# A change to a kernel

A Trainium2 kernel in raw Bass. Each change is traced through the code before it is run; then its result is given, and at the end why.

## The inputs

From the reference program:

~~~python
kernel_name = 'mk_decoder_postln_d1_seqx_r8_ea30e3'
~~~

The reference program's inputs, by name, type and shape:

~~~text
x: float32 [2, 256, 256]
ctx_2048: float32 [2, 512, 256]
mask_BxS2_ik0: int32 [2, 512]
L0_attn_W_in: float32 [256, 768]
L0_attn_b_in: float32 [768]
L0_attn_W_out: float32 [256, 256]
L0_attn_b_out: float32 [256]
L0_attn_gamma: float32 [256]
L0_attn_beta: float32 [256]
L0_xattn_Wq: float32 [256, 256]
L0_xattn_bq: float32 [256]
L0_xattn_Wk: float32 [256, 256]
L0_xattn_bk: float32 [256]
L0_xattn_Wv: float32 [256, 256]
L0_xattn_bv: float32 [256]
L0_xattn_Wo: float32 [256, 256]
L0_xattn_bo: float32 [256]
L0_xattn_ln_gamma: float32 [256]
L0_xattn_ln_beta: float32 [256]
L0_xattn_residual_scale: float32 []
L0_ffn_gate_w: float32 [704, 256]
L0_ffn_up_w: float32 [704, 256]
L0_ffn_down_w: float32 [256, 704]
L0_ffn_gate_s: float32 [704]
L0_ffn_up_s: float32 [704]
L0_ffn_down_s: float32 [256]
~~~

## The kernel

This version passes the check below. Parts that the changes do not touch are left out, as marked.

~~~python
from contextlib import ExitStack
import numpy as np
import concourse.bass as bass
from concourse import mybir
ALU = mybir.AluOpType
ACT = mybir.ActivationFunctionType
F32 = mybir.dt.float32
BF16 = mybir.dt.bfloat16
I32 = mybir.dt.int32
P = 128
B = 2
S = 256
T = 512
D = 256
ROT = D // 2
DC = D // P
TT = S // P
KT = T // P
NH = 16
HD = D // NH
HG = 4
NG = NH // HG
FC = 6
EPS = 1e-5
SCORE_SCALE = 1.0 / np.sqrt(HD)
E_LOW = float(np.exp(np.float32(-50.0)))
E_HIGH = float(np.exp(np.float32(50.0)))
MASKED = -3.0e38
STEPS = NG * KT
NE = 4
Q_PARTS = (0, 1, 2, 0, 1, 2, 0, 1)
K_PARTS = (0, 0, 0, 1, 1, 1, 2, 2)
C_GAMMA, C_BETA, C_BIN, C_BQ, C_BK, C_GS, C_US, C_RS = 0, 2, 4, 6, 8, 10, 16, 22
NCOL = 23
# ... lines 35 to 42 stand in the diff
        self.before = {}
        count = [0] * 8
        last = {}
        for name, banks in jobs:
# ... lines 47 to 53 left out
def after_weigh(b, s):
    jobs = []
    g = s // KT - 1
    if s % KT == 1 and g >= 0:
        jobs.append(("pvt", b, g))
    if s % KT == 3 and g == 1:
        jobs.append(("ctxt", b, 0))
    if b > 0:
        jobs += {1: [("pvt", b - 1, NG - 1)], 3: [("ctxt", b - 1, 1)], 5: [("delta", b - 1)],
                 13: [("x2t", b - 1)]}.get(s, [])
    return jobs
def plan():
    jobs = [
# ... lines 67 to 77 stand in the diff
        g = s // KT
        if s % KT == 0:
            jobs.append((("pv", b, g), [4 + g % 2]))
        for job in after_weigh(b, s):
            jobs.append((job, [7 if job[0] in ("delta", "x2t") else 6 + job[-1] % 2 if job[0] == "pvt" else 7]))
    jobs += [(("pvt", 1, NG - 1), [6]), (("gate", 0, 0), [0]), (("ctxt", 1, 1), [7]), (("up", 0, 0), [2]),
             (("delta", 1), [6]), (("gate", 0, 1), [1]), (("up", 0, 1), [3]),
             (("gate", 0, 2), [0]), (("up", 0, 2), [2]), (("down", 0, 0), [4]), (("x2t", 1), [7]),
             (("down", 0, 1), [5]),
             (("gate", 1, 0), [1]), (("up", 1, 0), [3]), (("gate", 1, 1), [0]), (("up", 1, 1), [2]),
             (("gate", 1, 2), [1]), (("up", 1, 2), [3]), (("down", 1, 0), [6]), (("down", 1, 1), [7])]
    return Plan(jobs), [name for name, _ in jobs]
PLAN, ORDER = plan()
def decoder_layer(nc, x, ctx_t, mask_cols, cols, rows, rope_cos, rope_sin, w_in, w_out,
                  wq_t, wk_t, wv_t, wo_t, gate_t, up_t, down_t, out):
    with ExitStack() as stack:
        def sb(name, shape, dt=F32):
            return stack.enter_context(nc.sbuf_tensor(name, shape, dt))
        def sem(name):
            return stack.enter_context(nc.semaphore(name))
        def per_batch(name):
            return [sem(f"{name}{b}") for b in range(B)]
        w_in_sb = sb("w_in_sb", [P, DC, 3 * D])
        w_out_sb = sb("w_out_sb", [P, DC, D])
        wq_sb = sb("wq_sb", [P, DC, D])
        wk_sb = sb("wk_sb", [P, DC, D])
        wv_sb = sb("wv_sb", [P, DC, D])
# ... lines 105 to 107 left out
        down_sb = sb("down_sb", [P, FC, D])
        col = sb("col", [P, NCOL])
        row = sb("row", [P, NROW])
# ... lines 111 to 120 left out
        mean_var = sb("mean_var", [P, B, TT, 2])
        var_eps = sb("var_eps", [P, B, TT])
        rstd = sb("rstd", [P, B, TT])
        rstd_rs = sb("rstd_rs", [P, B, TT])
# ... lines 125 to 136 left out
        x1 = sb("x1", [P, B * TT, D])
        x1b = sb("x1b", [P, B * TT, D])
        x1_t = sb("x1_t", [P, DC, B * S])
        ctx_sb = sb("ctx_sb", [P, DC, B * T])
        k_rest = sb("k_rest", [P, DC, T])
        k_part = [sb(f"k_part{i}", [P, DC, T], BF16) for i in range(3)]
        q_rest = sb("q_rest", [P, DC, S])
        q_part = [sb(f"q_part{i}", [P, DC, S], BF16) for i in range(3)]
        k_stack = sb("k_stack", [P, B, NH, T], BF16)
        q_stack = sb("q_stack", [P, B, NH, S], BF16)
# ... lines 147 to 152 left out
        delta = turned[:].rearrange("p t a r -> p t (a r)")
        x2 = x2b[:]
        x2_t = z_t[:]
        silu = k_rest[:].rearrange("p c (a s) -> p c a s", a=2)
        hidden = ctx_sb[:].rearrange("p c (f s) -> p (c f) s", s=S)[:, 0:FC]
        final = z[:]
        ps = stack.enter_context(nc.psum_tensor("ps", [P, 8, 512], F32))
        q_scratch = nc.dram_tensor("q_scratch", (B, 3, HD, NH, S), BF16, kind="Internal").ap()
        k_scratch = nc.dram_tensor("k_scratch", (B, 3, HD, NH, T), BF16, kind="Internal").ap()
        loaded = {n: sem(f"loaded_{n}") for n in
                  ("x0", "x1", "col", "row", "late_row", "cos", "sin", "mask", "ctx0", "ctx1", "wk", "wv", "w_kv", "w_q", "w_out",
                   "wq", "wo", "gate", "up", "down")}
        bank_filled = [sem(f"bank_filled{k}") for k in range(8)]
        bank_taken = [sem(f"bank_taken{k}") for k in range(8)]
        const_ready = sem("const_ready")
        ident_ready = sem("ident_ready")
        mask_ready = sem("mask_ready")
        res_ready = sem("res_ready")
        v_ones = sem("v_ones")
        var_ready = sem("var_ready")
        rstd_ready = sem("rstd_ready")
        dve_step = sem("dve_step")
        pool_step = sem("pool_step")
        z_ready = per_batch("z_ready")
        crossed_ready = per_batch("crossed_ready")
        prod_ready = per_batch("prod_ready")
        norms_ready, pair_ready = per_batch("norms_ready"), per_batch("pair_ready")
        x1_ready, x1b_ready, x2_ready = per_batch("x1_ready"), per_batch("x1b_ready"), per_batch("x2_ready")
        k1_ready, krest_ready = per_batch("k1_ready"), per_batch("krest_ready")
        k2_ready, k3_ready = per_batch("k2_ready"), per_batch("k3_ready")
        q1_ready, qrest_ready = per_batch("q1_ready"), per_batch("qrest_ready")
# ... lines 184 to 192 stand in the diff
            banks, n = PLAN.at[job]
            return bank_filled[banks[0]], n
        def taken(*job):
            banks, n = PLAN.at[job]
            return bank_taken[banks[0]], n
        def bank(*job):
            return PLAN.at[job][0][0]
        def full(*job):
            return bank_filled[bank(*job)], 1
        def take(*job):
            return bank_taken[bank(*job)], 1
        def used(n):
            if n % KT == KT - 1:
                return filled("pv", *divmod(n // KT, NG))
            return weights_used, n - n // KT + 1
        def exp_of(b, s):
            return b * STEPS + s + 1
        block = stack.enter_context(nc.Block())
        @block.sync
        def _(sp):
            def by_chunk(a):
                return a.rearrange("(c p) n -> p c n", p=P)
            def batch(b, n):
                return slice(n * b, n * (b + 1))
            x_v = x.rearrange("(t p) d -> p t d", p=P)
            sp.dma_start(x_sb[:, batch(0, TT)], x_v[:, batch(0, TT)]).then_inc(loaded["x0"], 16)
            sp.dma_start(w_in_sb[:, :, D:], by_chunk(w_in)[:, :, D:]).then_inc(loaded["w_kv"], 16)
            sp.dma_start(x_sb[:, batch(1, TT)], x_v[:, batch(1, TT)]).then_inc(loaded["x1"], 16)
            sp.dma_start(row[:, 0:R_BV], rows[:, 0:R_BV].to_broadcast([P, R_BV])).then_inc(loaded["row"], 16)
            sp.dma_start(cos[:], rope_cos.rearrange("(t p) d -> p t d", p=P)).then_inc(loaded["cos"], 16)
            sp.dma_start(sin[:], rope_sin.rearrange("(t p) d -> p t d", p=P)).then_inc(loaded["sin"], 16)
            sp.dma_start(w_in_sb[:, :, 0:D], by_chunk(w_in)[:, :, 0:D]).then_inc(loaded["w_q"], 16)
            sp.dma_start(w_out_sb[:], by_chunk(w_out)).then_inc(loaded["w_out"], 16)
            sp.dma_start(wk_sb[:], by_chunk(wk_t)).then_inc(loaded["wk"], 16)
            sp.dma_start(ctx_sb[:, :, batch(0, T)], by_chunk(ctx_t)[:, :, batch(0, T)]).then_inc(loaded["ctx0"], 16)
            sp.dma_start(wq_sb[:], by_chunk(wq_t)).then_inc(loaded["wq"], 16)
            sp.dma_start(wv_sb[:], by_chunk(wv_t)).then_inc(loaded["wv"], 16)
            sp.dma_start(row[:, R_BV:], rows[:, R_BV:].to_broadcast([P, NROW - R_BV])).then_inc(loaded["late_row"], 16)
            sp.dma_start(ctx_sb[:, :, batch(1, T)], by_chunk(ctx_t)[:, :, batch(1, T)]).then_inc(loaded["ctx1"], 16)
            sp.dma_start(wo_sb[:], by_chunk(wo_t)).then_inc(loaded["wo"], 16)
            sp.dma_start(gate_sb[:], by_chunk(gate_t)).then_inc(loaded["gate"], 16)
            sp.dma_start(up_sb[:], by_chunk(up_t)).then_inc(loaded["up"], 16)
            sp.dma_start(down_sb[:], by_chunk(down_t)).then_inc(loaded["down"], 16)
            def store_part(scratch, part, i, b, stored_):
# ... lines 237 to 243 stand in the diff
                store_part(q_scratch, q_part, i, b, q_stored)
            def stack_k(b, i):
                n, blocks = K_PARTS.index(i), K_PARTS.count(i)
                sp.wait_ge(k_stored[b][i], 16)
                sp.dma_start(k_stack[HD * n:HD * (n + blocks), b].rearrange("p h t -> p (h t)"),
                             k_scratch[b, i].rearrange("d h t -> d (h t)").unsqueeze(0).to_broadcast(
                                 [blocks, HD, NH * T])).then_inc(k_stacked[b], 16)
# ... lines 251 to 274 stand in the diff
            sp.wait_ge(stored, 16 * B * TT)
        @block.gpsimd
        def _(pool):
            steps = [0]
            def link(ins):
                steps[0] += 1
                ins.then_inc(pool_step, 1)
                pool.wait_ge(pool_step, steps[0])
            nc.gpsimd.memset(power[:], -0.5).then_inc(const_ready, 1)
            link(nc.gpsimd.memset(ident[:], 0.0))
# ... lines 285 to 294 left out
            nc.gpsimd.memset(v_sb[:, 0:KT], 1.0).then_inc(v_ones, 1)
            def cross_terms(b):
                pool.wait_ge(loaded["sin"], 16)
                pool.wait_ge(*taken("kv", b, 0))
                pool.wait_ge(*taken("kv", b, 1))
                if b > 0:
                    pool.wait_ge(prod_ready[b - 1], 2)
                for odd in range(2):
                    for t in range(TT):
                        last = nc.gpsimd.tensor_tensor(
                            crossed[:, t, :, odd::2], kv[:, t, :, 1 - odd:ROT:2],
                            sin[:, t, odd::2].unsqueeze(1).to_broadcast([P, 2, ROT // 2]), ALU.mult)
                last.then_inc(crossed_ready[b], 1)
            def norms(b):
                pool.wait_ge(norms_ready[b], 2 * TT)
                link(nc.gpsimd.tensor_tensor(norm_inv[:, b], norm_sq[:, b], power[:, 0:4].rearrange("p (a c) -> p a c", a=2), ALU.pow))
                nc.gpsimd.tensor_tensor(pair_inv[:, b], norm_inv[:, b, :, 0], norm_inv[:, b, :, 1], ALU.mult).then_inc(pair_ready[b], 1)
# ... lines 312 to 315 left out
            nc.gpsimd.memset(v_sb[:, KT:2 * KT], 1.0).then_inc(v_ones, 1)
            inverse_root(0)
            inverse_root(1)
            pool.wait_ge(loaded["late_row"], 16)
            for b in range(B):
                pool.wait_ge(x1_ready[b], 2)
# ... lines 322 to 327 stand in the diff
                pool.wait_ge(var_ready, uses[0])
                link(nc.gpsimd.tensor_tensor(rstd[:, b, :], var_eps[:, b, :], power[:, 0:TT], ALU.pow))
                nc.gpsimd.tensor_tensor(rstd_rs[:, b, :], rstd[:, b, :],
                                        res2[:, 0:1].to_broadcast([P, TT]), ALU.mult).then_inc(rstd_ready, 1)
# ... lines 332 to 341 left out
        def _(act):
            act.dma_start(col[:], cols).then_inc(loaded["col"], 16)
            act.dma_start(mask_sb[:], mask_cols).then_inc(loaded["mask"], 16)
            def k_first(b, c):
                act.wait_ge(*filled("k", b, c))
                if b > 0:
# ... lines 348 to 359 stand in the diff
                    act.wait_ge(q_stored[b - 1][0], 16)
                for c in range(DC):
                    last = nc.scalar.activation(q_part[0][:, c, :], ps[:, bank("q", b), S * c:S * (c + 1)], ACT.Identity,
                                                bias=col[:, C_BQ + c:C_BQ + c + 1])
                last.then_inc(q1_ready[b], 1)
            def q_second(b):
                act.wait_ge(*taken("q", b))
                if b > 0:
                    act.wait_ge(q_stored[b - 1][1], 16)
                nc.scalar.activation(q_part[1][:], q_rest[:], ACT.Copy).then_inc(q2_ready[b], 1)
            def z_scale(b):
                act.wait_ge(*filled("zt", b))
                for c in range(DC):
                    last = nc.scalar.activation(z_t[:, c, S * b:S * (b + 1)], ps[:, bank("zt", b), S * c:S * (c + 1)],
                                                ACT.Identity, scale=col[:, C_GAMMA + c:C_GAMMA + c + 1],
                                                bias=col[:, C_BETA + c:C_BETA + c + 1])
                last.then_inc(*take("zt", b))
            def square_norms(b, t):
                if b > 0 and t == 0:
                    act.wait_ge(norms_ready[b - 1], 2 * TT)
                act.wait_ge(*taken("kv", b, t))
# ... lines 381 to 383 left out
            def copy_t(job, b, dst):
                act.wait_ge(*filled(job, b))
                nc.scalar.activation(dst[:, :, S * b:S * (b + 1)],
                                     ps[:, bank(job, b), :].rearrange("p (c s) -> p c s", c=DC), ACT.Copy).then_inc(*take(job, b))
            nc.scalar.preload_act_table(ACT.Exp)
            act.wait_ge(loaded["col"], 16)
            z_scale(0)
            square_norms(0, 0)
            z_scale(1)
            square_norms(0, 1)
# ... lines 394 to 410 stand in the diff
                    kt = s % KT
                    e = exp_of(b, s)
                    act.wait_ge(*filled("scores", b, s))
                    if e > NE:
                        act.wait_ge(*used(e - NE - 1))
                    k0 = bank("scores", b, s)
                    nc.scalar.activation(weights[:, (e - 1) % NE], ps[:, k0:k0 + 2, :].rearrange("p a (h s) -> p (a h) s", h=2),
                                         ACT.Exp, scale=SCORE_SCALE,
                                         bias=mask_bias[:, b * KT + kt:b * KT + kt + 1]).then_inc(*take("scores", b, s))
# ... lines 420 to 426 stand in the diff
                pair[0] += 1
                if pair[0] > 2:
                    before = pair[0] - 3
                    act.wait_ge(*taken("up", before // (FC // 2), before % (FC // 2)))
                for i in range(2):
                    last = nc.scalar.activation(silu[:, (pair[0] - 1) % 2, i, :], ps[:, bank("gate", b, m), S * i:S * (i + 1)], ACT.Silu,
                                         scale=col[:, C_GS + 2 * m + i:C_GS + 2 * m + i + 1])
                last.then_inc(*take("gate", b, m))
            for m in range(FC // 2):
                silus(0, m)
            copy_t("x2t", 1, x2_t)
            for m in range(FC // 2):
                silus(1, m)
        @block.vector
        def _(dve):
            steps = [0]
            def link(ins):
                steps[0] += 1
                ins.then_inc(dve_step, 1)
                dve.wait_ge(dve_step, steps[0])
            roots, root_of = [0], [0] * B
            def row_of(start, width=D):
                return row[:, start:start + width].unsqueeze(1).to_broadcast([P, TT, width])
            def moments(b, src, scale=None, eps=EPS, tiles=range(TT)):
                tiles = list(tiles)
                for t in tiles:
                    last = nc.vector.bn_stats(stats[:, b, t, :], src(t))
# ... lines 454 to 458 left out
                nc.vector.tensor_scalar(var_eps[:, b, a:z_], mean_var[:, b, a:z_, 1], 1.0 if scale is None else scale,
                                        eps, ALU.mult, ALU.add).then_inc(var_ready, 1)
                roots[0] += 1
                root_of[b] = roots[0]
            def normalise(b, src, dst, ready, factor=rstd, tiles=range(TT)):
                dve.wait_ge(rstd_ready, root_of[b])
                for t in tiles:
                    nc.vector.tensor_scalar(dst(t), src(t), mean_var[:, b, t, 0:1], factor[:, b, t:t + 1],
                                            ALU.subtract, ALU.mult).then_inc(ready, 1)
# ... lines 468 to 472 left out
            nc.vector.tensor_scalar(mask_bias[:], mask_sb[:], 0.5, MASKED, ALU.is_le, ALU.mult).then_inc(mask_ready, 1)
# ... lines 474 to 476 left out
            nc.vector.tensor_tensor(res2[:, 1:2], res2[:, 0:1], res2[:, 0:1], ALU.mult).then_inc(res_ready, 1)
            dve.wait_ge(loaded["row"], 16)
# ... lines 479 to 482 left out
            def kv_bias(b, t):
# ... lines 484 to 486 left out
                nc.vector.tensor_tensor(kv[:, t].rearrange("p a d -> p (a d)"), ps[:, bank("kv", b, t), :],
                                        row[:, R_BKV:R_BKV + 2 * D], ALU.add).then_inc(*take("kv", b, t))
            def cosine_terms(b):
                dve.wait_ge(*taken("kv", b, 0))
                dve.wait_ge(*taken("kv", b, 1))
# ... lines 492 to 494 left out
                nc.vector.tensor_tensor(kv_prod[:, b, :, ROT:], kv[:, :, 0, ROT:], kv[:, :, 1, ROT:], ALU.mult).then_inc(prod_ready[b], 1)
            def products(b):
# ... lines 497 to 499 left out
                nc.vector.tensor_tensor(kv_prod[:, b, :, 0:ROT], turned[:, :, 0, :], turned[:, :, 1, :], ALU.mult).then_inc(prod_ready[b], 1)
            def gate_queries(b):
                dve.wait_ge(*filled("a", b))
                nc.vector.tensor_scalar(gate_a[:, b, :], ps[:, bank("a", b), 0:DC], 0.5, 0.5,
                                        ALU.mult, ALU.add).then_inc(*take("a", b))
                dve.wait_ge(*taken("a", b))
                dve.wait_ge(*filled("aq", b))
                for c in range(DC):
                    last = nc.vector.tensor_scalar(aq_t[:, c, S * b:S * (b + 1)], ps[:, bank("aq", b), S * c:S * (c + 1)],
                                            col[:, C_BIN + c:C_BIN + c + 1], gate_a[:, b, c:c + 1],
                                            ALU.add, ALU.mult)
                last.then_inc(*take("aq", b))
            def v_bias(b, n):
                dve.wait_ge(*filled("v", b, n))
                dve.wait_ge(v_ones, b + 1)
                for i in range(2):
                    kt = b * KT + 2 * n + i
                    last = nc.vector.tensor_tensor(v_sb[:, kt, :, 0:HD],
                                            ps[:, bank("v", b, n), D * i:D * (i + 1)].rearrange("p (h d) -> p h d", d=HD),
                                            row[:, R_BV:R_BV + D].rearrange("p (h d) -> p h d", d=HD), ALU.add)
                last.then_inc(*take("v", b, n))
            def stream1_sum(b):
                h1 = x2b[:, TT * b:TT * (b + 1)]
                dve.wait_ge(*filled("y", b))
                nc.vector.tensor_tensor(h1, ps[:, bank("y", b), :].rearrange("p (t d) -> p t d", t=TT), h1,
                                        ALU.add).then_inc(*take("y", b))
                dve.wait_ge(*taken("y", b))
                moments(b, lambda t: x2b[:, TT * b + t, :])
            def stream1_norm(b):
                normalise(b, lambda t: x2b[:, TT * b + t, :], lambda t: x1[:, TT * b + t, :], x1_ready[b])
# ... lines 530 to 544 stand in the diff
                    dve.wait_ge(q3_ready[b - 1], 1)
                for c in range(DC):
                    last = nc.vector.scalar_tensor_tensor(out=q_rest[:, c], in0=ps[:, bank("q", b), S * c:S * (c + 1)],
                                                          scalar=col[:, C_BQ + c:C_BQ + c + 1], in1=q_part[0][:, c],
                                                          op0=ALU.add, op1=ALU.subtract)
                last.then_inc(*take("q", b))
            def q_third(b):
# ... lines 552 to 554 left out
                nc.vector.tensor_tensor(q_part[2][:], q_rest[:], q_part[1][:], ALU.subtract).then_inc(q3_ready[b], 1)
            dve.wait_ge(loaded["cos"], 16)
            kv_bias(0, 0)
            kv_bias(0, 1)
            cosine_terms(0)
# ... lines 560 to 588 stand in the diff
                if n >= 2:
                    dve.wait_ge(*filled("pvt", *divmod(n - 2, NG)))
                nc.vector.tensor_copy(pv_sb[:, n % 2, :], ps[:, bank("pv", b, g), 0:S]).then_inc(*take("pv", b, g))
            def normalise_ctx(b, g):
                dve.wait_ge(*filled("pvt", b, g))
                t_view = ps[:, bank("pvt", b, g), 0:TT * P].rearrange("p (t h r) -> p t h r", t=TT, r=32)
                link(nc.vector.reciprocal(total_inv[:], t_view[:, :, :, HD]))
                for t in range(TT):
                    last = nc.vector.tensor_tensor(
                        ctx_out[:, t, g * HG * HD:(g + 1) * HG * HD].rearrange("p (h d) -> p h d", d=HD),
                        t_view[:, t, :, 0:HD], total_inv[:, t].unsqueeze(2).to_broadcast([P, HG, HD]), ALU.mult)
                last.then_inc(*take("pvt", b, g))
            def take_ctx(b, c):
                dve.wait_ge(*filled("ctxt", b, c))
                if b > 0:
                    dve.wait_ge(*filled("delta", b - 1))
                nc.vector.tensor_copy(ctx_out_t[:, c, :], ps[:, bank("ctxt", b, c), 0:S]).then_inc(*take("ctxt", b, c))
            def stream2_norm(b):
                dve.wait_ge(*filled("delta", b))
                nc.vector.tensor_tensor(delta, ps[:, bank("delta", b), :].rearrange("p (t d) -> p t d", t=TT),
                                        row_of(R_BO), ALU.add).then_inc(*take("delta", b))
# ... lines 610 to 624 stand in the diff
                normalise(b, lambda t: delta[:, t, :], lambda t: x2[:, TT * b + t, :], x2_ready[b])
            dve.wait_ge(res_ready, 2)
            for b in range(B):
                for s in range(STEPS):
                    e = exp_of(b, s)
# ... lines 630 to 635 stand in the diff
                            take_pv(b, g)
                        elif b > 0:
                            take_pv(b - 1, NG - 1)
                    if g >= 0 and s % KT == 2:
                        normalise_ctx(b, g)
                    if s % KT == 0 and g == 2:
# ... lines 642 to 650 left out
                    if b > 0 and s == 10:
                        stream2_sum(b - 1)
# ... lines 653 to 659 left out
            def gated(b, m):
                dve.wait_ge(*filled("up", b, m))
                pair[0] += 1
                dve.wait_ge(*taken("gate", b, m))
                if b > 0:
                    dve.wait_ge(*filled("down", b - 1, TT - 1))
                for i in range(2):
                    last = nc.vector.scalar_tensor_tensor(out=hidden[:, 2 * m + i, :], in0=ps[:, bank("up", b, m), S * i:S * (i + 1)],
                                                   scalar=col[:, C_US + 2 * m + i:C_US + 2 * m + i + 1],
                                                   in1=silu[:, (pair[0] - 1) % 2, i, :], op0=ALU.mult,
                                                   op1=ALU.mult)
                last.then_inc(*take("up", b, m))
            def output(b, tiles):
                tiles = list(tiles)
# ... lines 674 to 685 stand in the diff
            gated(0, 0)
            stream2_norm(1)
            stream2_scale(1)
            stream2_sum(1)
# ... lines 690 to 694 left out
            for m in range(FC // 2):
# ... lines 696 to 699 left out
        def _(pe):
            done = []
            def begin(*job):
                assert ORDER[len(done)] == job, (ORDER[len(done)], job)
                done.append(job)
                for earlier in PLAN.before[job]:
                    pe.wait_ge(*taken(*earlier))
            def transposes(job, src, ready, need):
                begin(*job)
                pe.wait_ge(ready, need)
                for c in range(DC):
                    for t in range(TT):
                        last = nc.tensor.transpose(ps[:, bank(*job), S * c + P * t:S * c + P * (t + 1)],
                                                   src[:, TT * job[1] + t, P * c:P * (c + 1)], ident[:])
                last.then_inc(*full(*job))
# ... lines 715 to 735 left out
            def token_proj(job, w, src, offset):
                begin(*job)
                for t in range(TT):
                    for i in range(DC):
                        last = nc.tensor.matmul(ps[:, bank(*job), D * t:D * (t + 1)],
                                                src[:, i, offset + P * t:offset + P * (t + 1)], w[:, i, :],
                                                start=(i == 0), stop=(i == DC - 1))
                last.then_inc(*full(*job))
# ... lines 744 to 752 left out
            def y_proj(b):
                pe.wait_ge(*taken("aq", b))
                token_proj(("y", b), w_out_sb, aq_t, S * b)
            def q_proj(b):
                pe.wait_ge(*taken("x1t", b))
                feature_proj(("q", b), wq_sb, x1_t)
            pe.wait_ge(ident_ready, 1)
            for _ in range(WARM_UP):
                nc.tensor.transpose(ps[:, 7, 0:P], ident[:], ident[:])
            transposes(("zt", 0), z, z_ready[0], 2)
            pe.wait_ge(loaded["w_kv"], 16)
            pe.wait_ge(*taken("zt", 0))
# ... lines 765 to 769 left out
            pe.wait_ge(*taken("zt", 1))
# ... lines 771 to 781 left out
            transposes(("x1t", 0), x1, x1_ready[0], 2)
            y_proj(1)
            pe.wait_ge(loaded["wq"], 16)
            q_proj(0)
# ... lines 786 to 807 stand in the diff
                e = exp_of(b, s)
                if kt == 0:
                    begin("pv", b, g)
                pe.wait_ge(clipped, e)
                for j in range(HG):
                    last = nc.tensor.matmul(ps[32 * j:32 * (j + 1), bank("pv", b, g), 0:S],
                                            v_sb[:, b * KT + kt, g * HG + j, :], weights[:, (e - 1) % NE, j, :],
                                            start=(kt == 0), stop=(kt == KT - 1))
                last.then_inc(*(full("pv", b, g) if kt == KT - 1 else (weights_used, 1)))
            def transpose_pv(b, g):
                n = b * NG + g
                begin("pvt", b, g)
                pe.wait_ge(*taken("pv", b, g))
                for t in range(TT):
                    last = nc.tensor.transpose(ps[:, bank("pvt", b, g), P * t:P * (t + 1)],
                                               pv_sb[:, n % 2, P * t:P * (t + 1)], ident[:])
                last.then_inc(*full("pvt", b, g))
            def transpose_ctx(b, c):
                begin("ctxt", b, c)
                pe.wait_ge(*taken("pvt", b, 2 * c))
                pe.wait_ge(*taken("pvt", b, 2 * c + 1))
                for t in range(TT):
                    last = nc.tensor.transpose(ps[:, bank("ctxt", b, c), P * t:P * (t + 1)],
                                               ctx_out[:, t, P * c:P * (c + 1)], ident[:])
                last.then_inc(*full("ctxt", b, c))
            def out_proj(b):
# ... lines 834 to 848 stand in the diff
                for s in range(STEPS):
# ... lines 850 to 857 stand in the diff
                        follow[job[0]](*job[1:])
            transpose_pv(1, NG - 1)
            def inner(kind, w, b, m):
                begin(kind, b, m)
                for i in range(2):
                    f = 2 * m + i
                    for c in range(DC):
                        last = nc.tensor.matmul(ps[:, bank(kind, b, m), S * i:S * (i + 1)], w[:, c, P * f:P * (f + 1)],
                                                x2_t[:, c, S * b:S * (b + 1)], start=(c == 0), stop=(c == DC - 1))
                last.then_inc(*full(kind, b, m))
            def down(b, t):
                begin("down", b, t)
                for f in range(FC):
                    pe.wait_ge(*taken("up", b, f // 2))
                    last = nc.tensor.matmul(ps[:, bank("down", b, t), 0:D], hidden[:, f, P * t:P * (t + 1)],
                                            down_sb[:, f, :], start=(f == 0), stop=(f == FC - 1))
                last.then_inc(*full("down", b, t))
            pe.wait_ge(loaded["gate"], 16)
            pe.wait_ge(loaded["up"], 16)
            pe.wait_ge(*taken("x2t", 0))
            inner("gate", gate_sb, 0, 0)
            transpose_ctx(1, 1)
            inner("up", up_sb, 0, 0)
            out_proj(1)
            inner("gate", gate_sb, 0, 1)
# ... lines 883 to 889 stand in the diff
            pe.wait_ge(*taken("x2t", 1))
            for m in range(FC // 2):
                inner("gate", gate_sb, 1, m)
                inner("up", up_sb, 1, m)
            down(1, 0)
            down(1, 1)
def kernel(x, ctx_2048, mask_BxS2_ik0, L0_attn_W_in, L0_attn_b_in, L0_attn_W_out, L0_attn_b_out,
           L0_attn_gamma, L0_attn_beta, L0_xattn_Wq, L0_xattn_bq, L0_xattn_Wk, L0_xattn_bk, L0_xattn_Wv,
           L0_xattn_bv, L0_xattn_Wo, L0_xattn_bo, L0_xattn_ln_gamma, L0_xattn_ln_beta,
           L0_xattn_residual_scale, L0_ffn_gate_w, L0_ffn_up_w, L0_ffn_down_w, L0_ffn_gate_s,
           L0_ffn_up_s, L0_ffn_down_s):
    import concourse.bacc as bacc
    from concourse.bass_utils import run_bass_kernel_spmd
    f32 = np.float32
    def chunked(a):
        return np.asarray(a).reshape(-1, P).T
# ... lines 906 to 913 stand in the diff
        np.asarray(L0_attn_b_in)[D:], L0_attn_b_out, L0_xattn_bv, L0_xattn_bo, L0_xattn_ln_gamma,
        L0_xattn_ln_beta, L0_ffn_down_s)])[None]
    inv_freq = f32(1.0) / f32(10000.0) ** (np.arange(0, ROT, 2, dtype=f32) / f32(ROT))
    angle = np.repeat(np.arange(S, dtype=f32)[:, None] * inv_freq[None, :], 2, axis=1)
    sign = np.tile(np.array([-1.0, 1.0], f32), ROT // 2)
    arrays = {
        "x": np.asarray(x).reshape(B * S, D),
        "ctx_t": np.asarray(ctx_2048).reshape(B * T, D).T,
        "mask_cols": np.asarray(mask_BxS2_ik0).reshape(B * KT, P).T,
        "cols": cols,
        "rows": rows,
        "rope_cos": np.cos(angle).astype(f32),
# ... lines 926 to 933 stand in the diff
        "up_t": padded(L0_ffn_up_w).T,
        "down_t": padded(np.asarray(L0_ffn_down_w).T),
    }
    arrays = {name: np.ascontiguousarray(a) for name, a in arrays.items()}
    nc = bacc.Bacc("TRN2", target_bir_lowering=False, num_devices=1)
    args = [nc.dram_tensor(name, a.shape, mybir.dt.from_np(a.dtype), kind="ExternalInput").ap()
            for name, a in arrays.items()]
    out = nc.dram_tensor("out", (B * S, D), F32, kind="ExternalOutput").ap()
    decoder_layer(nc, *args, out)
    result = run_bass_kernel_spmd(nc, [arrays], core_ids=[0])
    return result.results[0]["out"].reshape(B, S, D)
~~~

## The check

Each version is built for the chip and then run in the instruction-level simulator with its race detector on. The run must end, and the outputs must be finite and agree with the reference within bounds. A version can fail by a data race, a semaphore race, a deadlock, NaN or inf, wrong values, a read of memory that it has not written, or a refusal by the build. The simulator fills memory that was never written with NaN and refuses most reads of bytes that still belong to an earlier tile.

## Change 1, to the kernel above

~~~diff
--- before.py
+++ after.py
@@ -35,8 +35,6 @@
 R_BKV, R_BOUT, R_BV, R_BO, R_LG, R_LB, R_DS = 0, 512, 768, 1024, 1280, 1536, 1792
 NROW = 2048
 WARM_UP = 26
-def head_slot(h):
-    return h % (NH // DC) * DC + h // (NH // DC)
 class Plan:
     def __init__(self, jobs):
         self.at = {}
@@ -67,11 +65,12 @@
         (("zt", 0), [0]), (("kv", 0, 0), [1]), (("kv", 0, 1), [2]), (("zt", 1), [3]), (("aq", 0), [4]),
         (("kv", 1, 0), [5]), (("kv", 1, 1), [6]), (("a", 0), [0]), (("aq", 1), [7]), (("y", 0), [1]),
         (("k", 0, 0), [2]), (("a", 1), [3]), (("k", 0, 1), [0]), (("x1t", 0), [5]), (("y", 1), [6]),
-        (("q", 0), [4]), (("v", 0, 0), [7]), (("v", 0, 1), [1]), (("x1t", 1), [3]), (("q", 1), [5]),
-        (("k", 1, 0), [2]), (("k", 1, 1), [0]), (("v", 1, 0), [6]), (("v", 1, 1), [7]),
+        (("q", 0), [4]), (("v", 0, 0), [7]), (("v", 0, 1), [1]), (("k", 1, 0), [2]), (("x1t", 1), [3]),
+        (("k", 1, 1), [0]), (("q", 1), [5]), (("v", 1, 0), [6]),
     ]
     steps = [(b, s) for b in range(B) for s in range(STEPS)]
     jobs += [(("scores",) + steps[n], [2 * (n % 2), 2 * (n % 2) + 1]) for n in range(2)]
+    jobs += [(("v", 1, 1), [7])]
     for n, (b, s) in enumerate(steps):
         if n + 2 < len(steps):
             jobs.append((("scores",) + steps[n + 2], [2 * (n % 2), 2 * (n % 2) + 1]))
@@ -184,9 +183,11 @@
         q2_ready, q3_ready = per_batch("q2_ready"), per_batch("q3_ready")
         k_stored = [[sem(f"k_stored{b}{i}") for i in range(3)] for b in range(B)]
         q_stored = [[sem(f"q_stored{b}{i}") for i in range(3)] for b in range(B)]
-        k_stacked, q_stacked = per_batch("k_stacked"), per_batch("q_stacked")
+        k_stacked = per_batch("k_stacked")
+        q_stacked_first, q_stacked_rest = per_batch("q_stacked_first"), per_batch("q_stacked_rest")
         clipped = sem("clipped")
         weights_used = sem("weights_used")
+        down_scaled = sem("down_scaled")
         final_ready = sem("final_ready")
         stored = sem("stored")
         def filled(*job):
@@ -237,7 +238,7 @@
                 sp.dma_start(scratch[b, i].rearrange("d (h c) t -> h d (c t)", c=DC),
                              part[i][:].rearrange("p c t -> p (c t)")).then_inc(stored_[b][i], 16)
             def store_k(b, i):
-                sp.wait_ge(*[(k1_ready[b], DC), (k2_ready[b], 1), (k3_ready[b], 1)][i])
+                sp.wait_ge([k1_ready, k2_ready, k3_ready][i][b], DC)
                 store_part(k_scratch, k_part, i, b, k_stored)
             def store_q(b, i):
                 sp.wait_ge([q1_ready, q2_ready, q3_ready][i][b], 1)
@@ -251,24 +252,29 @@
             def stack_q(b):
                 for i in range(3):
                     sp.wait_ge(q_stored[b][i], 16)
-                for n in range(0, len(Q_PARTS), 3):
-                    parts = Q_PARTS[n:n + 3]
-                    sp.dma_start(q_stack[HD * n:HD * (n + len(parts)), b].rearrange("p h t -> p (h t)"),
-                                 q_scratch[b, 0:len(parts)].rearrange("i d h t -> (i d) (h t)")).then_inc(q_stacked[b], 16)
-            for b in range(B):
-                for i in range(3):
-                    (store_k if b == 0 else store_q)(b, i)
-                if b == 0:
-                    stack_k(b, 0)
-                for i in range(3):
-                    (store_q if b == 0 else store_k)(b, i)
-                if b == 0:
-                    stack_k(b, 1)
-                    stack_k(b, 2)
-                stack_q(b)
-                if b > 0:
-                    for i in range(3):
-                        stack_k(b, i)
+                for h, done in ((slice(0, HG), q_stacked_first[b]), (slice(HG, NH), q_stacked_rest[b])):
+                    for rows, times, parts in ((slice(0, 6 * HD), 2, 3), (slice(6 * HD, P), 1, 2)):
+                        src = q_scratch[b, 0:parts, :, h].rearrange("i d h t -> (i d) (h t)")
+                        if times > 1:
+                            src = src.unsqueeze(0).to_broadcast([times, parts * HD, (h.stop - h.start) * S])
+                        sp.dma_start(q_stack[rows, b, h].rearrange("p h t -> p (h t)"), src).then_inc(done, 16)
+            store_k(0, 0)
+            store_k(0, 1)
+            stack_k(0, 0)
+            store_k(0, 2)
+            stack_k(0, 1)
+            store_q(0, 0)
+            store_q(0, 1)
+            store_q(0, 2)
+            stack_k(0, 2)
+            stack_q(0)
+            for i in range(3):
+                store_k(1, i)
+            for i in range(3):
+                store_q(1, i)
+            for i in range(3):
+                stack_k(1, i)
+            stack_q(1)
             for n in range(B * TT):
                 sp.wait_ge(final_ready, n + 1)
                 sp.dma_start(out[n * P:(n + 1) * P, :], final[:, n, :]).then_inc(stored, 16)
@@ -322,6 +328,9 @@
                 nc.gpsimd.tensor_tensor(x1b[:, TT * b:TT * (b + 1)], x1[:, TT * b:TT * (b + 1)],
                                         row[:, R_LB:R_LB + D].unsqueeze(1).to_broadcast([P, TT, D]),
                                         ALU.add).then_inc(x1b_ready[b], 1)
+            pool.wait_ge(loaded["down"], 16)
+            nc.gpsimd.tensor_tensor(down_sb[:], down_sb[:], row[:, R_DS:R_DS + D].unsqueeze(1).to_broadcast([P, FC, D]),
+                                    ALU.mult).then_inc(down_scaled, 1)
             pool.wait_ge(res_ready, 2)
             def after_cross(b):
                 uses[0] += 1
@@ -348,12 +357,11 @@
                     act.wait_ge(k_stored[b - 1][0], 16)
                 nc.scalar.activation(k_part[0][:, c, :], ps[:, bank("k", b, c), :], ACT.Identity,
                                      bias=col[:, C_BK + c:C_BK + c + 1]).then_inc(k1_ready[b], 1)
-            def k_second(b):
-                act.wait_ge(*taken("k", b, 0))
-                act.wait_ge(*taken("k", b, 1))
+            def k_second(b, c):
+                act.wait_ge(*taken("k", b, c))
                 if b > 0:
                     act.wait_ge(k_stored[b - 1][1], 16)
-                nc.scalar.activation(k_part[1][:], k_rest[:], ACT.Copy).then_inc(k2_ready[b], 1)
+                nc.scalar.activation(k_part[1][:, c], k_rest[:, c], ACT.Copy).then_inc(k2_ready[b], 1)
             def q_first(b):
                 act.wait_ge(*filled("q", b))
                 if b > 0:
@@ -394,17 +402,19 @@
             square_norms(1, 0)
             square_norms(1, 1)
             k_first(0, 0)
+            k_second(0, 0)
             k_first(0, 1)
             copy_t("x1t", 0, x1_t)
-            k_second(0)
+            k_second(0, 1)
             q_first(0)
             q_second(0)
+            k_first(1, 0)
+            k_second(1, 0)
             copy_t("x1t", 1, x1_t)
+            k_first(1, 1)
+            k_second(1, 1)
             q_first(1)
             q_second(1)
-            k_first(1, 0)
-            k_first(1, 1)
-            k_second(1)
             act.wait_ge(mask_ready, 1)
             for b in range(B):
                 for s in range(STEPS):
@@ -420,7 +430,7 @@
                     if b == 1 and s == STEPS - 1:
                         copy_t("x2t", 0, x2_t)
             nc.scalar.preload_act_table(ACT.Silu)
-            act.wait_ge(k3_ready[1], 1)
+            act.wait_ge(k3_ready[1], DC)
             pair = [0]
             def silus(b, m):
                 act.wait_ge(*filled("gate", b, m))
@@ -530,15 +540,15 @@
             def k_remainder(b, c):
                 dve.wait_ge(k1_ready[b], c + 1)
                 if b > 0:
-                    dve.wait_ge(k3_ready[b - 1], 1)
+                    dve.wait_ge(k3_ready[b - 1], c + 1)
                 nc.vector.scalar_tensor_tensor(out=k_rest[:, c], in0=ps[:, bank("k", b, c), :],
                                                scalar=col[:, C_BK + c:C_BK + c + 1], in1=k_part[0][:, c],
                                                op0=ALU.add, op1=ALU.subtract).then_inc(*take("k", b, c))
-            def k_third(b):
-                dve.wait_ge(k2_ready[b], 1)
+            def k_third(b, c):
+                dve.wait_ge(k2_ready[b], c + 1)
                 if b > 0:
                     dve.wait_ge(k_stored[b - 1][2], 16)
-                nc.vector.tensor_tensor(k_part[2][:], k_rest[:], k_part[1][:], ALU.subtract).then_inc(k3_ready[b], 1)
+                nc.vector.tensor_tensor(k_part[2][:, c], k_rest[:, c], k_part[1][:, c], ALU.subtract).then_inc(k3_ready[b], 1)
             def q_remainder(b):
                 dve.wait_ge(q1_ready[b], 1)
                 if b > 0:
@@ -560,29 +570,30 @@
             products(0)
             kv_bias(1, 0)
             kv_bias(1, 1)
+            gate_queries(0)
             cosine_terms(1)
-            gate_queries(0)
             products(1)
             stream1_sum(0)
+            k_remainder(0, 0)
             stream1_norm(0)
             gate_queries(1)
-            k_remainder(0, 0)
             k_remainder(0, 1)
+            k_third(0, 0)
             stream1_sum(1)
-            k_third(0)
+            k_third(0, 1)
             q_remainder(0)
             stream1_norm(1)
             q_third(0)
             dve.wait_ge(loaded["late_row"], 16)
             v_bias(0, 0)
             v_bias(0, 1)
+            k_remainder(1, 0)
+            k_third(1, 0)
+            k_remainder(1, 1)
+            k_third(1, 1)
             q_remainder(1)
             q_third(1)
-            k_remainder(1, 0)
-            k_remainder(1, 1)
             v_bias(1, 0)
-            k_third(1)
-            v_bias(1, 1)
             def take_pv(b, g):
                 n = b * NG + g
                 dve.wait_ge(*filled("pv", b, g))
@@ -610,15 +621,17 @@
                 dve.wait_ge(*taken("delta", b))
                 moments(b, lambda t: delta[:, t, :], scale=res2[:, 1:2])
             def stream2_scale(b):
+                for t in range(TT):
+                    last = nc.vector.scalar_tensor_tensor(out=delta[:, t, :], in0=delta[:, t, :], scalar=mean_var[:, b, t, 0:1],
+                                                          in1=row[:, R_LG:R_LG + D], op0=ALU.subtract, op1=ALU.mult)
+                link(last)
+            def stream2_sum(b):
                 dve.wait_ge(rstd_ready, root_of[b])
+                dve.wait_ge(x1b_ready[b], 1)
                 for t in range(TT):
-                    last = nc.vector.tensor_scalar(delta[:, t, :], delta[:, t, :], mean_var[:, b, t, 0:1], rstd_rs[:, b, t:t + 1],
-                                                   ALU.subtract, ALU.mult)
+                    last = nc.vector.scalar_tensor_tensor(out=delta[:, t, :], in0=delta[:, t, :], scalar=rstd_rs[:, b, t:t + 1],
+                                                          in1=x1b[:, TT * b + t], op0=ALU.mult, op1=ALU.add)
                 link(last)
-                link(nc.vector.tensor_tensor(delta, delta, row_of(R_LG), ALU.mult))
-            def stream2_sum(b):
-                dve.wait_ge(x1b_ready[b], 1)
-                link(nc.vector.tensor_tensor(delta, delta, x1b[:, TT * b:TT * (b + 1)], ALU.add))
             def stream2_moments(b):
                 moments(b, lambda t: delta[:, t, :])
             def stream2(b):
@@ -630,6 +643,8 @@
                     dve.wait_ge(*taken("scores", b, s))
                     w = weights[:, (e - 1) % NE].rearrange("p h s -> p (h s)")
                     nc.vector.tensor_scalar(w, w, E_HIGH, E_LOW, ALU.min, ALU.max).then_inc(clipped, 1)
+                    if b == 0 and s == 1:
+                        v_bias(1, 1)
                     g = s // KT - 1
                     if s % KT == 0:
                         if g >= 0:
@@ -674,12 +689,10 @@
                 dve.wait_ge(*((x2_ready[B - 1], TT) if b == 0 else (final_ready, TT * b)))
                 for t in tiles:
                     dve.wait_ge(*filled("down", b, t))
-                    nc.vector.tensor_tensor(delta[:, t, :], ps[:, bank("down", b, t), 0:D], row[:, R_DS:R_DS + D],
-                                            ALU.mult).then_inc(*take("down", b, t))
-                dve.wait_ge(*taken("down", b, tiles[-1]))
+                    nc.vector.tensor_tensor(delta[:, t, :], ps[:, bank("down", b, t), 0:D], x2[:, TT * b + t, :],
+                                            ALU.add).then_inc(*take("down", b, t))
                 for t in tiles:
-                    last = nc.vector.tensor_tensor(delta[:, t, :], delta[:, t, :], x2[:, TT * b + t, :], ALU.add)
-                link(last)
+                    dve.wait_ge(*taken("down", b, t))
                 moments(b, lambda t: delta[:, t, :], tiles=tiles)
                 normalise(b, lambda t: delta[:, t, :], lambda t: final[:, TT * b + t, :], final_ready, tiles=tiles)
             take_ctx(1, 1)
@@ -786,22 +799,26 @@
             pe.wait_ge(loaded["wv"], 16)
             token_proj(("v", 0, 0), wv_sb, ctx_sb, 0)
             token_proj(("v", 0, 1), wv_sb, ctx_sb, S)
-            transposes(("x1t", 1), x1, x1_ready[1], 2)
-            q_proj(1)
             pe.wait_ge(loaded["ctx1"], 16)
             k_proj(1, 0)
+            transposes(("x1t", 1), x1, x1_ready[1], 2)
             k_proj(1, 1)
+            q_proj(1)
             token_proj(("v", 1, 0), wv_sb, ctx_sb, T)
-            token_proj(("v", 1, 1), wv_sb, ctx_sb, T + S)
             def scores(b, s):
                 g, kt = divmod(s, KT)
                 begin("scores", b, s)
+                if s == 0:
+                    pe.wait_ge(k_stacked[b], 16 * 3)
+                    pe.wait_ge(q_stacked_first[b], 16 * 2)
+                if s == KT:
+                    pe.wait_ge(q_stacked_rest[b], 16 * 2)
                 k0 = bank("scores", b, s)
                 for j in range(HG):
                     h = g * HG + j
                     last = nc.tensor.matmul(ps[:, k0 + j // 2, S * (j % 2):S * (j % 2 + 1)],
-                                            k_stack[:, b, head_slot(h), P * kt:P * (kt + 1)],
-                                            q_stack[:, b, head_slot(h), :], start=True, stop=True)
+                                            k_stack[:, b, h, P * kt:P * (kt + 1)],
+                                            q_stack[:, b, h, :], start=True, stop=True)
                 last.then_inc(*full("scores", b, s))
             def weigh(b, s):
                 g, kt = divmod(s, KT)
@@ -834,15 +851,12 @@
                 pe.wait_ge(*taken("ctxt", b, 0))
                 pe.wait_ge(*taken("ctxt", b, 1))
                 token_proj(("delta", b), wo_sb, ctx_out_t, 0)
-            def attention_ready(b):
-                pe.wait_ge(k_stacked[b], 16 * 3)
-                pe.wait_ge(q_stacked[b], 16 * 3)
             follow = {"pvt": transpose_pv, "ctxt": transpose_ctx, "delta": out_proj,
                       "x2t": lambda b: transposes(("x2t", b), x2, x2_ready[b], 2)}
             pe.wait_ge(loaded["wo"], 16)
-            attention_ready(0)
             scores(0, 0)
             scores(0, 1)
+            token_proj(("v", 1, 1), wv_sb, ctx_sb, T + S)
             for b in range(B):
                 pe.wait_ge(*taken("v", b, 0))
                 pe.wait_ge(*taken("v", b, 1))
@@ -850,8 +864,6 @@
                     if s + 2 < STEPS:
                         scores(b, s + 2)
                     elif b + 1 < B:
-                        if s + 2 == STEPS:
-                            attention_ready(b + 1)
                         scores(b + 1, s + 2 - STEPS)
                     weigh(b, s)
                     for job in after_weigh(b, s):
@@ -883,7 +895,7 @@
             inner("up", up_sb, 0, 1)
             inner("gate", gate_sb, 0, 2)
             inner("up", up_sb, 0, 2)
-            pe.wait_ge(loaded["down"], 16)
+            pe.wait_ge(down_scaled, 1)
             down(0, 0)
             transposes(("x2t", 1), x2, x2_ready[1], 2)
             down(0, 1)
@@ -906,8 +918,11 @@
     def padded(a):
         a = np.asarray(a)
         return np.concatenate([a, np.zeros((FC * P - a.shape[0],) + a.shape[1:], a.dtype)])
+    def heads_paired(a):
+        a = np.asarray(a)
+        return a.reshape(NH // DC, DC, HD, -1).transpose(1, 0, 2, 3).reshape(a.shape)
     cols = np.concatenate([chunked(L0_attn_gamma), chunked(L0_attn_beta), chunked(np.asarray(L0_attn_b_in)[:D]),
-                           chunked(L0_xattn_bq), chunked(L0_xattn_bk), chunked(padded(L0_ffn_gate_s)),
+                           chunked(heads_paired(L0_xattn_bq)), chunked(heads_paired(L0_xattn_bk)), chunked(padded(L0_ffn_gate_s)),
                            chunked(padded(L0_ffn_up_s)),
                            np.broadcast_to(np.asarray(L0_xattn_residual_scale), (P, 1))], axis=1)
     rows = np.concatenate([np.asarray(a) for a in (
@@ -926,8 +941,8 @@
         "rope_sin": (np.sin(angle) * sign).astype(f32),
         "w_in": np.asarray(L0_attn_W_in),
         "w_out": np.asarray(L0_attn_W_out),
-        "wq_t": np.asarray(L0_xattn_Wq).T,
-        "wk_t": np.asarray(L0_xattn_Wk).T,
+        "wq_t": heads_paired(L0_xattn_Wq).T,
+        "wk_t": heads_paired(L0_xattn_Wk).T,
         "wv_t": np.asarray(L0_xattn_Wv).T,
         "wo_t": np.asarray(L0_xattn_Wo).T,
         "gate_t": padded(L0_ffn_gate_w).T,
~~~

### Trace

1. The diff, in order.
- `head_slot` goes; `heads_paired` permutes Wq, Wk, bq, bk on the host.
- Plan: k(1,·), x1t(1), q(1) reordered; v(1,1) on bank 7 follows the first two scores.
- Semaphores: `q_stacked` splits in two; `down_scaled` is new.
- SP: `store_k` waits DC for every part; `stack_q` splits by heads; new store order.
- Pool: scales `down_sb` by row R_DS.
- ACT and DVE: `k_second`, `k_third` work per chunk; calls move; `v_bias(1, 1)` enters the loop.
- DVE: `stream2_scale`, `stream2_sum`, `output` fused.
- PE: new order; stacked waits move into `scores`; `down` waits `down_scaled`.

2. Does dropping `head_slot` mix heads? The store writes `"d (h c) t -> h d (c t)"`, so chunk c, block h8 goes to slot 2·h8+c. `a.reshape(8, 2, 16, -1).transpose(1, 0, 2, 3)` puts old head 2·h8+c at row c·128+h8·16. Slot 0 is head 0, slot 5 (c=1, h8=2) is head 5, slot 15 (c=1, h8=7) is head 15. Biases take the same permutation through `reshape(a.shape)`. V and Wo were in natural order and stay so. The numbering agrees.

3. Is each q_stack row written before use? Rows 0:96 receive parts 0,1,2 twice (2·48) and rows 96:128 parts 0,1 (32 rows), which is `Q_PARTS`. In the source, i steps 16·4096 and d steps 4096, so (i d) is one even step; head steps 256, the count of tokens, so head and token merge. Heads 0:4 give 1024 columns, heads 4:16 give 3072. The broadcast source has the form that `stack_k` uses. Each semaphore gets two DMAs of 16 and the wait is 32, the full sum; the Trainium skill's DMA page says only the full count shows that all data landed. `scores(b, 0)` uses heads 0 to 3; `s == KT` is 4, the first use of head 4. The loop target `rows` is local to `stack_q`, so the outer tensor is untouched.

4. Plan against PE. Plan: q0, v00, v01, k10, x1t1, k11, q1, v10, scores 0, scores 1, v11. PE calls the same sequence, so `assert ORDER[len(done)] == job` holds here. Prior bank holders: k10 bank 2 had k00; x1t1 bank 3 had a1; k11 bank 0 had k01; q1 bank 5 had x1t0; v10 bank 6 had y1; v11 bank 7 had v00. Each has a consumer earlier in the streams. Scores 0 takes banks 0,1 after k11 and v01; scores 1 takes 2,3 after k10 and x1t1. The body of `Plan` is left out, but `begin` waits on its earlier jobs.

5. Chunked K remainder, b=0: ACT `k_first(0,0)` makes k1=1; DVE `k_remainder(0,0)` writes k_rest[:,0] and takes bank 2; ACT `k_second(0,0)` waits that take and makes k2=1; `k_third(0,0)` waits 1 and makes k3=1. Chunk 1 carries these to 2. For b=1, can `k_remainder(1,0)` overwrite k_rest[:,0] too soon? It waits `k3_ready[0]` at 1, which implies both readers of that chunk finished. Can `k_second(1,0)` overwrite part 1 while `k_third(0,0)` reads? Its wait on taken k(1,0) carries that same k3, and `k_stored[0][1]` covers the store. `k_third(1,c)` waits `k_stored[0][2]`. `k_first(1,c)` waits `k_stored[0][0]`, and ACT has already seen taken k(0,c). SP stores wait DC=2 in all three cases.

6. Cycle hunt in the prologue. ACT stops at `k_second(0,0)` until DVE passes `stream1_sum(0)`, which needs y0; PE issues y0 before k00 and needs taken aq0, taken kv00 and loads. `gate_queries(0)` now precedes `cosine_terms(1)`: a0 follows kv10 and kv11 on PE, whose takes are already made, and needs batch 0's products and norms; DVE has issued `products(0)`. Pool lines 312 to 315 are left out, but `cross_terms(1)` needs the sin load, taken kv(1,·) and `prod_ready[0]`, all satisfied before this point, and batch norms need squares behind kv takes. No return edge appears.

7. Further: DVE `k_remainder(0,1)` needs k1=2, which ACT supplies after `k_second(0,0)`. `stream1_sum(1)` needs y1, behind x1t0, which needs x1 from `stream1_norm(0)`, already issued. `q_remainder(0)` needs `q_first(0)`, after `k_second(0,1)`. Then v00, v01; k10; ACT copies x1t1, fed by `stream1_norm(1)` before `q_third(0)`; k11; q1. DVE follows k10, k11, q1, v10. SP's `stack_q(0)` before `store_k(1, ·)` needs only `q_third(0)`, which DVE issues before `k_remainder(1,0)`. Everything drains.

8. Is V for batch 1 ready? PE issues v11 after scores 1 and before `weigh(0,0)`; DVE consumes it after clip 2, which needs only scores 1. PE at b=1 start waits for taken v(1,0) and v(1,1). `v_ones` reaches 2. `hidden` overlays ctx_sb, yet DVE waits filled v11 long before `gated`. `silu` overlays k_rest; ACT waits `k3_ready[1]` at 2, the new total.

9. Scaled down weights: Pool already waited `late_row`, and R_DS 1792:2048 lies in that load; it waits `loaded["down"]`. Operands are fp32 SBUF [P,6,256], legal for Pool. The column factor commutes with the contraction over f. PE's `down_scaled` wait stands before the first `down`. Pool's later `after_cross` is merely delayed by a load issued up front.

10. Fused cross stream. Does `stream2_scale` lose a needed wait by dropping `rstd_ready`? It reads delta and `mean_var`; delta was waited through taken delta. The aggregation lines 454 to 458 are left out, but the printed `var_eps` op reads the same `mean_var` straight after them on DVE. The factor arrives in `stream2_sum`, which waits rstd at `root_of[b]` and x1b. (delta−mean)·LG·rstd_rs+x1b equals the old formula; `link(last)` orders the two passes, with strict FIFO on VectorE per the Trainium skill's tensor engine page.

11. `output`: in0 is PSUM, in1 is SBUF x2, one PSUM input, so the limit on the Trainium skill's PSUM page holds. The x2 wait stands first, and each tile's take is waited before `moments`. The removed link is replaced by those waits.

12. No fault was found. The riskiest access is the per-chunk rewrite of k_rest and k_part for batch 1, closed by `dve.wait_ge(k3_ready[b - 1], c + 1)` together with the taken wait in `k_second` and the `k_stored` waits. The forecast is a pass.

Verdict before the run: it passes the check (chance of passing: 90 in 100).

### Result

The version passed the check.

## Why change 1 passed

A near version failed with a semaphore race:

~~~text
SemaphoreRace: PE (I-938) waits for semaphore $191 q_stacked0 >= 32, which can be met by SP (I-91) (incremented it to 16), SP (I-92) (incremented it to 32) and also by SP (I-93) (incremented it to 48), SP (I-94) (incremented it to 64): on hardware the wait may pass after either.
~~~

From that version to this one:

~~~diff
--- before.py
+++ after.py
@@ -184,5 +184,6 @@
         k_stored = [[sem(f"k_stored{b}{i}") for i in range(3)] for b in range(B)]
         q_stored = [[sem(f"q_stored{b}{i}") for i in range(3)] for b in range(B)]
-        k_stacked, q_stacked = per_batch("k_stacked"), per_batch("q_stacked")
+        k_stacked = per_batch("k_stacked")
+        q_stacked_first, q_stacked_rest = per_batch("q_stacked_first"), per_batch("q_stacked_rest")
         clipped = sem("clipped")
         weights_used = sem("weights_used")
@@ -252,10 +253,10 @@
                 for i in range(3):
                     sp.wait_ge(q_stored[b][i], 16)
-                for h in (slice(0, HG), slice(HG, NH)):
+                for h, done in ((slice(0, HG), q_stacked_first[b]), (slice(HG, NH), q_stacked_rest[b])):
                     for rows, times, parts in ((slice(0, 6 * HD), 2, 3), (slice(6 * HD, P), 1, 2)):
                         src = q_scratch[b, 0:parts, :, h].rearrange("i d h t -> (i d) (h t)")
                         if times > 1:
                             src = src.unsqueeze(0).to_broadcast([times, parts * HD, (h.stop - h.start) * S])
-                        sp.dma_start(q_stack[rows, b, h].rearrange("p h t -> p (h t)"), src).then_inc(q_stacked[b], 16)
+                        sp.dma_start(q_stack[rows, b, h].rearrange("p h t -> p (h t)"), src).then_inc(done, 16)
             store_k(0, 0)
             store_k(0, 1)
@@ -810,7 +811,7 @@
                 if s == 0:
                     pe.wait_ge(k_stacked[b], 16 * 3)
-                    pe.wait_ge(q_stacked[b], 16 * 2)
+                    pe.wait_ge(q_stacked_first[b], 16 * 2)
                 if s == KT:
-                    pe.wait_ge(q_stacked[b], 16 * 4)
+                    pe.wait_ge(q_stacked_rest[b], 16 * 2)
                 k0 = bank("scores", b, s)
                 for j in range(HG):
~~~

The easiest place to break was the split of Q stacking by heads, which lets `scores(b, 0)` start once heads 0 to 3 have landed. `stack_q` issues four DMAs per batch without a wait between them.

In the near version all four incremented `q_stacked[b]`, and PE waited for `16 * 2` at `s == 0`. The message says the wait for 32 can be met by I-91 and I-92, and also by I-93 and I-94. The Trainium skill's DMA page gives the mechanism: each of up to 16 engines posts its own +1, DMAs complete in no fixed order, so increments of a later DMA can fill a count before an earlier one has landed. PE could then read unlanded rows of `q_stack`.

This version passes `done` as `q_stacked_first[b]` for `slice(0, HG)` and `q_stacked_rest[b]` for `slice(HG, NH)`. Each semaphore receives two DMAs, 32 in all, and each wait asks for 32. Two DMAs still share a semaphore, but only the full sum meets the wait, so their order does not matter.

The kernel before the change was protected the same way: three DMAs on `q_stacked[b]` and a wait for `16 * 3`. The rule comes from the message and the DMA page. This version on a chip: not run.

The trace in hindsight. The forecast was right. Step 3 decided it: two DMAs of 16 on each Q semaphore, a wait for 32, "the full sum", with head 4 first used at `s == KT`, which is 4. The near version's run confirms that this is the line that matters. Step 12 nevertheless named the `k_rest` and `k_part` rewrite as riskiest; its closing waits also hold.

Steps 4, 6 and 10 rested partly on left-out lines: the body of `Plan`, the Pool calls and the aggregation after `bn_stats`. The pass settles those doubts for the simulator only.

To carry over. When a wait on a group of DMAs is divided so that a consumer can start early, count every DMA that increments the semaphore: a wait for less than their total needs a semaphore of its own, unless the later DMAs are held back until that wait has passed or until the DMAs that it counts have completed.
